# A change to a kernel

A Trainium2 kernel in raw Bass. Each change is traced through the code before it is run; then its result is given, and at the end why.

## The inputs

From the reference program:

~~~python
kernel_name = 'mk_conv_preact_d4_conv_nchw32_r4_dac04b'
~~~

The reference program's inputs, by name, type and shape:

~~~text
x: float32 [16, 32, 64, 64]
L0_conv_weight: float32 [32, 32, 3, 3]
L0_conv_bias: float32 [32]
L1_conv_weight_ih: float32 [96, 96]
L1_conv_bias_ih: float32 [96]
L1_conv_weight_hh: float32 [96, 32]
L1_conv_bias_hh: float32 [96]
L2_conv_w_real: float32 [32, 32, 16, 16]
L2_conv_w_imag: float32 [32, 32, 16, 16]
L3_conv_kernel_re: float32 [32, 32, 64, 33]
L3_conv_kernel_im: float32 [32, 32, 64, 33]
L3_conv_bias: float32 [32, 1, 1]
~~~

## The kernel

This version passes the check below. Parts that the changes do not touch are left out, as marked.

~~~python
import numpy as np
import concourse.bass as bass
from concourse import mybir
from contextlib import ExitStack
F32 = mybir.dt.float32
ALU = mybir.AluOpType
ACT = mybir.ActivationFunctionType
B, C, H, W = 16, 32, 64, 64
HM = 4
H4 = H // HM
P = HM * C
ROWS = H4 * W
KW = W // 2
NYQ = W // 2 + 1
PADK = NYQ + 1
MODES = 16
GB = 4
NG = B // GB
TILE = 2 * HM * B
XT = 2 * B
CHUNK_T = 16
CHUNK = CHUNK_T * XT
NCHUNK = 2 * H * 4 // CHUNK_T
PLANES = 3 * HM * B
EPS = 1e-5
WARM_X, WARM_CONV_NORM, WARM_SCAN_END, WARM_OPERAND, WARM_SQUARES, WARM_NORM = 6, 8, 8, 16, 8, 16
def constants():
# ... lines 28 to 31 left out
    ident = np.eye(P)
    group = np.kron(np.ones((HM, HM)), np.kron(np.eye(C // 2), np.ones((2, 2)))) / (2 * HM)
    fw = np.zeros((2, W, 2, 2, PADK))
    k = np.arange(NYQ)
    at = np.where(k < KW, 8 * (k // 8) + 2 * (k % 4) + (k // 4) % 2, KW)
    for b in range(2):
        fw[b][:, 0, b, at] = cos[:, :NYQ]
        fw[b][:, 1, b, at] = -sin[:, :NYQ]
    fh = np.stack([np.stack([cos, -sin], 1), np.stack([sin, cos], 1)])
    j = np.arange(H)
    row = 4 * (2 * (j // 8) + j % 2) + (j // 2) % 4
    ih = np.stack([np.stack([cos, sin], 1), np.stack([-sin, cos], 1)], 1)[:, :, :, row].reshape(P, P)
    p = np.arange(KW)
    kw = 16 * (p // 16) + 4 * (p % 4) + (p // 4) % 4
    scale = np.where(kw == 0, 0.5, 2.0)[:, None] / (H * W)
    back_r = cos[kw] * scale
    back_i = -sin[kw] * scale
    back_i[0] = 0.5 * (-1.0) ** np.arange(W) / (H * W)
    iw = np.concatenate([np.kron(np.eye(2), back_r), np.kron(np.eye(2), back_i)])
    parts = dict(ident=ident, fw=fw.reshape(P, -1), fh=fh.reshape(P, -1), ih=ih, iw=iw)
    return group.astype(np.float32), {k: v.astype(np.float32) for k, v in parts.items()}
KEPT_COLS = dict(ident=P, ih=P, iw=2 * W)
FORWARD_COLS = dict(fw=4 * PADK, fh=2 * H)
def program(nc, x, conv_w, conv_b, scan_wi, scan_wh, scan_b, w2, w3, w9, out_b, group_d, const_d, out):
    ctx = ExitStack()
    with ctx:
        def sem(name):
            return ctx.enter_context(nc.semaphore(name))
        def sb(name, cols):
            return ctx.enter_context(nc.sbuf_tensor(name, [P, cols], F32))
        image = sb("image", B * ROWS)
        spec = sb("spec", 2 * H * 4 * XT)
        work = sb("work", B * ROWS + 256)
        kept = sb("kept", sum(KEPT_COLS.values()))
        nf = sum(FORWARD_COLS.values())
        matrices = sb("matrices", 2 * H * B + H * B // 2)
        forward_m = matrices[:, 0:nf]
# ... lines 69 to 72 left out
        psum = ctx.enter_context(nc.psum_tensor("psum", [P, 8, 512], F32))
        cm = {}
# ... lines 75 to 80 left out
        def sm(n):
            at[0] += n
            return small[:, at[0] - n:at[0]]
# ... lines 84 to 100 left out
        PADW = W + 2
        upper = [spec[:, i * H4 * PADW:(i + 1) * H4 * PADW] for i in range(2)]
        lower = [spec[:, (2 + i) * H4 * PADW:(3 + i) * H4 * PADW] for i in range(2)]
        HB = B * H4 // 2
        off = 4 * H4 * PADW
        def scan_buf():
            nonlocal off
            off += HB
            return spec[:, off - HB:off]
# ... lines 110 to 113 left out
        def edges_of(h, parity):
            at_ = (2 * parity + h) * HB
            return upper_e[:, at_:at_ + HB], lower_e[:, at_:at_ + HB]
# ... lines 117 to 120 left out
        NBR = B // 2 * (H4 + 1)
# ... lines 122 to 124 left out
        def straddled(h, q, first):
            return straddle[h][q].rearrange("p (b h) -> p b h", h=H4 + 1)[:, :, first:first + H4]
# ... lines 127 to 142 left out
        by_kw = work[:, 8192:12288]
# ... lines 144 to 178 left out
        half2 = sem("half2")
        stat2, sum2, dev2 = sem("stat2"), sem("sum2"), sem("dev2")
        stat3, sum3, dev3 = sem("stat3"), sem("sum3"), sem("dev3")
        diag_zeroed = sem("diag_zeroed")
        l2_pos, l2_pool, l2_neg = sem("l2_pos"), sem("l2_pool"), sem("l2_neg")
        l2_done, l2_moved = sem("l2_done"), sem("l2_moved")
        l2_added, l2_pool_added = sem("l2_added"), sem("l2_pool_added")
        sq_done, sq_summed = sem("sq_done"), sem("sq_summed")
        pos_ready, pos_pool, neg_ready = sem("pos_ready"), sem("pos_pool"), sem("neg_ready")
        mix_done, y_moved = sem("mix_done"), sem("y_moved")
        nyq_moved, sym, sym_pool = sem("nyq_moved"), sem("sym"), sem("sym_pool")
        ystaged = sem("ystaged")
        a_done, a_act, a_dve = sem("a_done"), sem("a_act"), sem("a_dve")
        b_done, b_act, b_dve = sem("b_done"), sem("b_act"), sem("b_dve")
        c_done, image_done = sem("c_done"), sem("image_done")
        stored = sem("stored")
        def steps_mean(n):
            return 1 + n + 2
        def steps_var(n):
            return steps_mean(n) + 3
        def steps_all(n):
            return steps_var(n) + 2
        KGN = steps_all(GB)
        EXTRA0 = steps_all(1) + steps_all(GB - 1) - KGN
        HALF_ADDED = 4 + 15 - 4
        L2_ADDED = 3 + 2 * HALF_ADDED
        STAT3 = 12
        ENERGY = 8.0 / (H * W) ** 2
        ds = bass.ds
        def images(j, n=GB):
            return image[:, ds(j * (GB * ROWS), n * ROWS)]
        def sc0_ready(j, u):
            return steps_all(1) if j is None and u == 0 else EXTRA0 + KGN * (1 if j is None else j + 1)
        def rows_of(buf, u):
            return buf[u % 2].rearrange("p (h w) -> p h w", w=PADW)[:, :, 1:1 + W]
        def source(j, u):
            return image[:, ds(j * (GB * ROWS) + u * ROWS, ROWS)].rearrange("p (h w) -> p h w", w=W)
        def to_cols(op, j, u, cols, *func, **kw_):
            dst = columns.rearrange("p (w b h) -> p w b h", b=B, h=H4)[:, cols, ds(j * GB + u, 1), :] \
                .rearrange("p w o h -> p (o h) w")
            src = image[:, ds(j * (GB * ROWS) + u * ROWS, ROWS)].rearrange("p (h w) -> p h w", w=W)[:, :, cols]
            return op(dst, src, *func, **kw_)
        def to_stage(copy, j, q, *func, rows_=slice(0, H4)):
            src = images(j)[:, q * 2 * ROWS:(q + 1) * 2 * ROWS].rearrange("p (b h w) -> p b h w", b=2, w=W)
            dst = stage[:, q * 2 * ROWS:(q + 1) * 2 * ROWS].rearrange("p (h b w) -> p b h w", b=2, w=W)
            return copy(dst[:, :, rows_], src[:, :, rows_], *func)
        def by_channel(copy, dst, n, *func):
            to = dst.rearrange("p (c m e) -> p m c e", m=P, e=2)[:, 16 * n:16 * n + 16]
            return copy(to, psum[:, n, :].rearrange("p (m c e) -> p m c e", m=16, e=2), *func)
        def to_by_h(copy, k, q, ri, *func):
            banks, chans = (2, 3) if k < 5 else (1, 2)
            at_ = (2 * k + 4) % 8
            src = psum[H * q:H * q + H, at_:at_ + banks, 0:4 * PADK * chans] \
                .rearrange("p n (c r m e) -> p n c r m e", c=chans, r=2, e=2)[:, :, :, ri]
            dst = by_h[H * ri:H * ri + H, :].rearrange("p (q m c e) -> p q m c e", q=2, c=C, e=2) \
                [:, q, :, 6 * k:6 * k + banks * chans].rearrange("p m (n c) e -> p n c m e", n=banks)
            return copy(dst, src, *func)
        def to_spectrum(copy, j, n, *func):
            if n < 8:
                g, t = n // 4, n % 4
                src = psum[:, n, :].rearrange("p (b r k) -> p k r b", b=GB, r=2)
                dst = spec[:, :].rearrange("p (g k t r b) -> p g t k r b", g=2, k=H, t=4, r=2)
                dst = dst[:, g, t, :, :, ds(j * GB, GB)]
            else:
                src = psum[:, 0, 0:2 * 16 * GB].rearrange("p (b r k) -> p b r k", b=GB, r=2)
                dst = spec9.rearrange("p (k r b) -> p b r k", k=16, r=2)[:, ds(j * GB, GB)]
            return copy(dst, src, *func)
        rstd_bank = psum[:, 5, 256:256 + B]
        def positive(multiply, slot, m, columns_, dev):
            src = columns_[C * m:C * m + C, :].rearrange("p (t r b) -> p t r b", r=2, b=B)
            dst = diag[slot][C * m:C * m + C, :].rearrange("p (t k q b) -> p t k q b", k=3, q=4, b=B)[:, :, 1:3, m, :]
            scale = dev[C * m:C * m + C, :].unsqueeze(1).unsqueeze(1).broadcast_to([C, CHUNK_T, 2, B])
            return multiply(dst, src, scale, ALU.mult)
        def negated(multiply, slot, m, columns_, dev):
            src = columns_[C * m:C * m + C, :].rearrange("p (t r b) -> p t r b", r=2, b=B)[:, :, 1]
            dst = diag[slot][C * m:C * m + C, :].rearrange("p (t k q b) -> p t k q b", k=3, q=4, b=B)[:, :, 0, m, :]
            scale = dev[C * m:C * m + C, :].unsqueeze(1).broadcast_to([C, CHUNK_T, B])
            return multiply(dst, src, scale, ALU.mult)
        def negative(activation, slot, m):
            d = diag[slot][C * m:C * m + C, :].rearrange("p (t k q b) -> p t k q b", k=3, q=HM, b=B)
            return activation(d[:, :, 0, m, :], d[:, :, 2, m, :], ACT.Copy, scale=-1.0)
        def chunk(c):
            return spec[:, ds(c * CHUNK, CHUNK)]
        def low_result(t, m, half):
            return psum[C * t:C * t + C, 2 * half:2 * half + 2, :] \
                .rearrange("p n (k r q b) -> p (n k) r q b", k=4, r=2, q=4)[:, :, :, m, :]
        def low_copy(m, half):
            return l2_copy[C * m:C * m + C, half * CHUNK // 2:(half + 1) * CHUNK // 2] \
                .rearrange("p (k r b) -> p k r b", r=2, b=B)
        def add_low(add, t, m, half):
            res = low_copy(m, half) if t == 3 else low_result(t, m, half)
            low = spec[C * m:C * m + C, 2 * half * CHUNK:2 * (half + 1) * CHUNK] \
                .rearrange("p (k t r b) -> p k t r b", t=4, r=2, b=B)[:, :, t]
            return add(low, low, res, ALU.add)
        ON_POOL = [(3, m) for m in range(HM)]
        def symmetrise_step(add, ri, half_b, t_buf, k):
            part = slice(half_b * (B // 2), (half_b + 1) * (B // 2))
            y0 = spec[0:C, 0:H * 4 * XT].rearrange("p (k r q b) -> p k r q b", r=2, q=4, b=B)[:, :, ri, 0, part]
            n32 = nyq[0:C, :].rearrange("p (r k b) -> p r k b", r=2, b=B)[:, 1 - ri, :, part]
            ts = t_buf[0:C, :].rearrange("p (k b) -> p k b", b=B // 2)
            back_ = slice(H - 1, 0, -1)
            mirror = ALU.add if ri == 0 else ALU.subtract
            if k == 0:
                return add(ts[:, 1:H], y0[:, 1:H], y0[:, back_], mirror)
            if k == 1:
                return add(ts[:, 0:1], y0[:, 0:1], y0[:, 0:1], mirror)
            if k == 2:
                return add(ts, ts, n32, ALU.subtract if ri == 0 else ALU.add)
            if k == 3:
                return add(y0[:, 1:H], ts[:, 1:H], n32[:, back_], ALU.add)
            return add(y0[:, 0:1], ts[:, 0:1], n32[:, 0:1], ALU.add)
        BY_ACT, BY_DVE = (0, 1, 3, 4, 6, 7), (2, 5)
        T_ORDER = (4, 6, 0, 2, 5, 7, 1, 3)
        def to_kw(copy, k, x_, ri, *func):
            src = psum[H * x_:H * x_ + H, 2 * k:2 * k + 2, :].rearrange("p n (o r h e) -> p (n o) r h e", o=4, r=2, e=2)[:, :, ri]
            dst = by_kw[H * ri:H * ri + H, :].rearrange("p (x h o e) -> p x o h e", x=2, o=C, e=2)[:, x_, 8 * k:8 * k + 8]
            return copy(dst, src, *func)
        block = ctx.enter_context(nc.Block())
        @block.sync
        def _(sp):
            for u in range(GB):
                sp.dma_start(image[:, u * ROWS:(u + 1) * ROWS], x[:, u * ROWS:(u + 1) * ROWS]).then_inc(x_first[u], 16)
            sp.wait_ge(conv_w_in, 16 * 6)
            for j in range(1, NG):
                sp.dma_start(images(j), x[:, j * GB * ROWS:(j + 1) * GB * ROWS]).then_inc(x_in[j], 16)
            sp.wait_ge(scan_zeroed, 1)
            sv = scan_m[:, :].rearrange("p (k m) -> p k m", m=P)
            for hi in range(HM):
                lo, up = max(0, hi - 1), min(HM, hi + 2)
                sp.dma_start(sv[C * hi:C * hi + C, 0:3, C * lo:C * up],
                             scan_wi[:, :, C * (lo - hi + 1):C * (up - hi + 1)]).then_inc(scan_w_in, 16)
# ... lines 310 to 312 left out
            sp.dma_start(sv[0:C, 0:3, P - C:P], scan_wi[:, :, 0:C]).then_inc(scan_w_in, 16)
            sp.dma_start(kept[:, :], const_d[:, 0:sum(KEPT_COLS.values())]).then_inc(const_in, 16)
            sp.dma_start(forward_m, const_d[:, sum(KEPT_COLS.values()):]).then_inc(const_in, 16)
            SIDES = ((upper_e, slice(0, P // 2)), (lower_e, slice(P // 2, P)))
            def first_current(h):
                for e, q in SIDES:
                    sp.dma_start(e[q, 2 * HB + h * HB:2 * HB + (h + 1) * HB],
                                 columns[q, 2 * HB + h * HB:2 * HB + (h + 1) * HB]).then_inc(cur_first[h], 16)
            def current(w, parity):
                for e, q in SIDES:
                    sp.dma_start(e[q, parity * 2 * HB:(parity + 1) * 2 * HB],
                                 columns[q, ds(w * (2 * HB), 2 * HB)]).then_inc(cur_in[parity], 16)
# ... lines 325 to 338 left out
            current(W - 1, 1)
            sp.wait_ge(state_ready[0], W)
            sp.wait_ge(state_ready[1], W)
            sp.dma_start(w2_m, w2).then_inc(w2_in, 16)
            for i in range(4):
                sp.wait_ge(l2_done, i + 1)
                sp.dma_start(w3_m[i], w3[:, i * 1024:(i + 1) * 1024]).then_inc(w3_in[i], 16)
            sp.wait_ge(mix_done, 1)
            sp.dma_start(w3_m[0], w9).then_inc(w3_in[0], 16)
            with sp.Fori(1, NCHUNK // 4) as q:
                for i in range(4):
                    sp.wait_ge(mix_done, q * 4 + (i - 2))
                    slot = (i + 1) % 4
                    sp.dma_start(w3_m[slot], w3[:, ds(q * 4096 + i * 1024, 1024)]).then_inc(w3_in[slot], 16)
            with sp.Fori(0, NG - 1) as j:
                sp.wait_ge(image_done, j * 16 + 16)
                sp.dma_start(out[:, ds(j * (GB * ROWS), GB * ROWS)], images(j)).then_inc(stored, 16)
            last = (NG - 1) * GB * ROWS
            for i in range(4):
                sp.wait_ge(image_done, (NG - 1) * 16 + 4 * (i + 1))
                band = [t[:, last:last + GB * ROWS].rearrange("p (b i m) -> p b i m", b=GB, i=4)[:, :, i] for t in (out, image)]
                sp.dma_start(band[0], band[1]).then_inc(stored, 16)
            sp.wait_ge(stored, 16 * (NG + 3))
        @block.gpsimd
        def _(pool):
            pool.dma_start(group_m[:, :], group_d).then_inc(group_in, 16)
            for hm in range(HM):
                q = slice(C * hm, C * hm + C)
                pool.dma_start(bias_c[q, :], conv_b).then_inc(conv_b_in, 16)
            for hm in range(HM):
                q = slice(C * hm, C * hm + C)
                pool.dma_start(bias_o[q, :], out_b).then_inc(small_in, 16)
                pool.dma_start(bias_s[q, :], scan_b).then_inc(small_in, 16)
            nc.gpsimd.memset(scan_m[:, :], 0.0).then_inc(scan_zeroed, 1)
            def normalise_parts(j, u, first=False):
                pool.wait_ge(stat0, sc0_ready(None if first else j, u))
                if not (first and u < 2):
                    pool.wait_ge(conv_done, j * 8 + 2 * (u - 1))
# ... lines 377 to 394 left out
            def add_state(h, w):
                col = image[:, h * (B // 2 * ROWS):(h + 1) * (B // 2 * ROWS)] \
                    .rearrange("p (n w) -> p n w", w=W)[:, :, ds(w, 1)]
                nc.gpsimd.tensor_tensor(col, col, state[h].unsqueeze(2), ALU.add).then_inc(added[h], 1)
            def scan_step(h, w):
                pool.wait_ge(mix_ready[h], w)
                pool.wait_ge(keep_ready[h], w)
                of = [t[h][ROWS_01].rearrange("p (b h) -> p b h", h=H4) for t in (mix, keep)]
                nc.gpsimd.tensor_tensor(straddled(h, ROWS_01, 0), *of, ALU.subtract).then_inc(lower_ready[h], 1)
                pool.wait_ge(state_ready[h], w + 1)
                add_state(h, w)
# ... lines 406 to 435 left out
            for half in range(2):
                pool.wait_ge(l2_moved, HM * (half + 1))
                pool.wait_ge(sq_done, 2 * half + 3)
                for i, (t, m) in enumerate(ON_POOL):
                    pool.wait_ge(*((l2_pool_added, half * HM + i) if i or half else (l2_pool, 8)))
                    add_low(nc.gpsimd.tensor_tensor, t, m, half).then_inc(l2_pool_added, 1)
            pool.wait_ge(l2_pool_added, HM * 2)
# ... lines 443 to 480 left out
        def _(pe):
# ... lines 482 to 484 left out
            def keep_warm(n, data):
                for _ in range(n):
                    mm(psum[:, 4, 0:P], data, data, start=True, stop=True)
            def sum0_of(lo, n, need):
                pe.wait_ge(stat0, need)
                mm(psum[:, 7, 2 * lo:2 * (lo + n)], group_m[:, :], mv0[:, 2 * lo:2 * (lo + n)],
                   start=True, stop=True).then_inc(sum0, 1)
            def sum1_of(lo, n, need):
                pe.wait_ge(stat1, need)
                mm(psum[:, 6, 2 * lo:2 * (lo + n)], group_m[:, :], mv1[:, 2 * lo:2 * (lo + n)],
                   start=True, stop=True).then_inc(sum1, 1)
# ... lines 496 to 535 left out
            QUARTERS = [slice(C * hm, C * hm + C) for hm in range(HM)]
            def from_state(h, g, starts=False):
                moving = (straddled(h, slice(0, P), 0), state[h], state[h], straddled(h, slice(0, P), 1))
                for hm in (1, 2, 0, 3):
                    last = mm(psum[QUARTERS[hm], 4 * h + g, 0:HB], sv[:, g, QUARTERS[hm]], moving[hm],
                              start=starts, stop=True)
                return last
            def from_column(h, g, parity, stops=False):
                up, lo = edges_of(h, parity)
                for q, e in zip(QUARTERS, (up, up, lo, lo)):
                    last = mm(psum[q, 4 * h + g, 0:HB], sv[:, 3 + g, q], e, start=True, stop=stops)
                return last
# ... lines 548 to 585 left out
            def transposes(j, first=False):
                for n in range(8):
                    if first and n % 2 == 0 and n < 4:
                        pe.wait_ge(staged[0], 1 + n // 2)
                    elif n % 4 == 0:
                        pe.wait_ge(staged[n // 4], j + (2 if n == 0 else 1))
                    if not first and n % 2 == 0:
                        pe.wait_ge(w_act, j * 12 + (n - 6))
# ... lines 594 to 596 left out
                        last = nc.tensor.transpose(psum[:, n, P * i:P * i + P], sg[:, n // 4, h4, :, :], cm["ident"])
                    last.then_inc(t_done, 1)
            def over_w(j, first):
                pe.wait_ge(t_act, j * 6 + 6)
                pe.wait_ge(t_dve, j * 2 + 2)
                for k in range(6):
# ... lines 603 to 613 left out
                    last.then_inc(w_done, 1)
            def over_h(j, last_group=False):
                pe.wait_ge(w_act, j * 12 + 12)
                pe.wait_ge(w_dve, j * 12 + 12)
                for n in range(8):
                    if not last_group:
                        if n in BY_DVE:
                            pe.wait_ge(t_dve, j * 2 + (3 + BY_DVE.index(n)))
                        else:
                            pe.wait_ge(t_act, j * 6 + (7 + BY_ACT.index(n)))
                    for b in range(GB):
                        last = mm(psum[:, n, 2 * H * b:2 * H * b + 2 * H], bh[:, b, n % 2, 4 * (n // 2):4 * (n // 2) + 4], cm["fh"],
                                  start=True, stop=True)
                    last.then_inc(h_done, 1)
                if last_group:
                    pe.wait_ge(h_act, j * 6 + 2)
                    pe.wait_ge(stat2, B + 2)
                    mm(psum[:, 1, 0:2 * B], group_m, mv, start=True, stop=True).then_inc(sum2, 1)
                pe.wait_ge(h_act, j * 6 + 1)
                fh = cm["fh"].rearrange("p (r k) -> p r k", r=2)
# ... lines 634 to 648 left out
            def tiles(weights, planes, bank, done, starts=True):
                wt = weights.rearrange("p (t r o) -> p t r o", r=2, o=C)
                pl = planes.rearrange("p (t m) -> p t m", m=PLANES)
                for k in range(CHUNK_T // 4):
                    for r, from_, to in ((0, 64, 192), (1, 0, 128)):
                        for q in range(4):
                            o = psum[C * q:C * q + C, bank, TILE * k:TILE * k + TILE]
                            t = 4 * k + q
                            last = mm(o, wt[:, t, r, :], pl[:, t, from_:to], start=starts and k == 0 and r == 0,
                                      stop=r == 1, skip_group_check=True)
                last.then_inc(done, 1)
            def sum_squares(s_):
                pe.wait_ge(sq_done, s_ + 2 + s_ // 4)
                mm(psum[:, 6 + s_ // 4, :], group_m, squares[s_], start=s_ % 4 == 0, stop=s_ % 4 == 3
                   ).then_inc(sq_summed, 1)
# ... lines 664 to 673 left out
            pe.wait_ge(stat3, 1)
            mm(psum[:, 5, 0:B], group_m, delta, start=True, stop=True).then_inc(sum3, 1)
            for s_ in range(4, 8):
                if s_ == 6:
# ... lines 678 to 680 left out
            def mix(s_, slot, bank, weights_in, y_needed, starts=True):
                pe.wait_ge(w3_in[slot], weights_in)
                pe.wait_ge(pos_ready, s_ * 3 + 3)
                pe.wait_ge(pos_pool, s_ * 2 + 2)
                pe.wait_ge(neg_ready, s_ * 3 + 3)
                if y_needed is not None:
                    pe.wait_ge(y_moved, y_needed)
                tiles(w3_m[slot], diag[slot], bank, mix_done, starts)
# ... lines 689 to 695 left out
            ys = ystage.rearrange("p (g k r q b) -> p g k r q b", g=2, k=H, r=2, q=4)
            kh = by_kh.rearrange("p (o m e) -> p m o e", m=P, e=2)
            kwv = by_kw.rearrange("p (x h m e) -> p x h e m", x=2, m=P, e=2)
            def back_transposes(j, first):
                if first:
                    src = spec[:, :].rearrange("p (g k r q b) -> p g k r q b", g=2, k=H, r=2, q=4)
                    pe.wait_ge(nyq_moved, 8)
                    pe.wait_ge(sym, 10)
                    pe.wait_ge(sym_pool, 10)
                else:
                    src = ys
                    pe.wait_ge(ystaged, j + 1)
                for i_, n in enumerate(T_ORDER if first else range(8)):
                    if first and i_ == 2:
                        pe.wait_ge(y_moved, NCHUNK)
                    if not first and n % 2 == 0:
                        pe.wait_ge(b_act, j * 8 + (n - 6))
                        pe.wait_ge(b_dve, j * 8 + (n - 6))
                    b, g = n // 2, n % 2
                    for i in range(4):
                        last = nc.tensor.transpose(psum[:, n, P * i:P * i + P], src[:, g, :, :, i, b], cm["ident"])
                    last.then_inc(a_done, 1)
            def back(j, first, last_group=False):
                pe.wait_ge(a_act, j * 6 + 6)
                pe.wait_ge(a_dve, j * 2 + 2)
                for n in range(8):
                    if not first:
                        pe.wait_ge(image_done, j * 16 + (2 * n - 14))
                    for i in range(4):
                        last = mm(psum[:, n, P * i:P * i + P], kh[:, :, 2 * n + i // 2, i % 2], cm["ih"],
                                  start=True, stop=True)
                    last.then_inc(b_done, 1)
                if not last_group:
                    back_transposes(j + 1, False)
                pe.wait_ge(b_act, j * 8 + 8)
                pe.wait_ge(b_dve, j * 8 + 8)
                for n in range(8):
                    if not last_group:
                        if n in BY_DVE:
                            pe.wait_ge(a_dve, j * 2 + (3 + BY_DVE.index(n)))
                        else:
                            pe.wait_ge(a_act, j * 6 + (7 + BY_ACT.index(n)))
                    for i in range(2):
                        for x_ in range(2):
                            at_ = 256 * i + 128 * x_
                            last = mm(psum[:, n, at_:at_ + 128], kwv[:, x_, n, i], cm["iw"], start=True, stop=True)
                    last.then_inc(c_done, 1)
            back_transposes(0, True)
            back(0, True)
            with pe.Fori(1, NG - 1) as j:
                back(j, False)
            back(NG - 1, False, True)
        @block.scalar
        def _(act):
            a = nc.scalar.activation
            def deviation(d, v_, lo, n, stat_sem, need, dev_sem):
                act.wait_ge(stat_sem, need)
                a(d[:, lo:lo + n], v_[:, lo:lo + n], ACT.Sqrt, bias=eps_c).then_inc(dev_sem, 1)
            def normalise(j, u, first=False):
                act.wait_ge(stat0, sc0_ready(None if first else j, u))
                if not (first and u < 2):
                    act.wait_ge(conv_done, j * 8 + 2 * (u - 1))
                up, lo, x_ = rows_of(upper, u), rows_of(lower, u), source(j, u)
                for to, of, q in ((up, x_, slice(0, P - C)), (lo, x_, slice(2 * C, P))):
                    a(to[q], of[q], ACT.Identity, scale=sc0[j % 2][q, u:u + 1], bias=sh0[j % 2][q, u:u + 1]).then_inc(norm_act, 1)
            def to_columns(j, images_):
                for u in images_:
                    to_cols(a, j, u, slice(0, W), ACT.Identity, scale=sc1[:, u:u + 1],
                            bias=sh1[:, u:u + 1]).then_inc(columns_ready, 1)
# ... lines 765 to 800 left out
            for row, o in ((C, slice(P // 2, P)), (2 * C, slice(0, P // 2))):
                a(sv[row:row + C, 3:7, o], turned[row:row + C, :, o], ACT.Copy).then_inc(bias_written, 1)
            conv_group(NG - 1, False, True)
            before = (NG - 1) * KGN
# ... lines 805 to 814 left out
            def state_edges(h, w):
                act.wait_ge(state_ready[h], w + 1)
                a(straddled(h, ROWS_23, 1), state[h][ROWS_23].rearrange("p (b h) -> p b h", h=H4),
                  ACT.Copy).then_inc(sedge_ready[h], 1)
            def reset_gate(h, w):
                act.wait_ge(r_sum[h], w)
                a(gr[h], psum[:, 4 * h, 0:HB], ACT.Sigmoid).then_inc(r_gate[h], 1)
            def update_gate(h, w):
                act.wait_ge(z_sum[h], w)
                a(gz[h], psum[:, 4 * h + 1, 0:HB], ACT.Sigmoid).then_inc(z_gate[h], 1)
            def candidate(h, w):
                act.wait_ge(pre_ready[h], w)
                a(gn[h], pre2[h], ACT.Tanh).then_inc(n_gate[h], 1)
            def scan_step(w):
                reset_gate(0, w)
                update_gate(0, w)
                state_edges(1, w - 1)
                candidate(0, w)
                reset_gate(1, w)
                update_gate(1, w)
                state_edges(0, w)
                candidate(1, w)
# ... lines 837 to 844 left out
            for i in range(2):
                to_stage(a, 0, 0, ACT.Copy, rows_=slice(8 * i, 8 * i + 8)).then_inc(staged[0], 1)
            act.wait_ge(added[1], W)
            def move_by_w(j):
                for i, n in enumerate(BY_ACT):
                    act.wait_ge(t_done, j * 8 + (n + 1))
                    by_channel(a, by_w, n, ACT.Copy).then_inc(t_act, 1)
            def forward(j, last_group=False):
                for k in range(6):
                    act.wait_ge(w_done, j * 6 + (k + 1))
                    for ri in range(2):
                        to_by_h(a, k, 0, ri, ACT.Copy).then_inc(w_act, 1)
                if not last_group:
                    move_by_w(j + 1)
                else:
                    a(primed, eps_c, ACT.Sqrt).then_inc(table_in, 1)
                for n in (0, 1, 2, 4, 6, 8):
                    act.wait_ge(h_done, j * 9 + (n + 1))
                    to_spectrum(a, j, n, ACT.Copy).then_inc(h_act, 1)
                    if last_group and n == 8:
                        act.wait_ge(stat2, B + 5)
                        a(rstd_in[:, 0:B], var[:, 0:B], ACT.Sqrt, bias=eps_c).then_inc(dev2, 1)
            move_by_w(0)
            act.wait_ge(t_done, 8)
            to_stage(a, 1, 1, ACT.Copy).then_inc(staged[1], 1)
            with act.Fori(0, NG - 1) as j:
                forward(j)
            forward(NG - 1, True)
            def square(s_):
                if s_ >= 6:
                    act.wait_ge(sq_summed, s_ - 1)
                buf = squares[s_]
                a(buf, chunk(s_ % 4), ACT.Square).then_inc(sq_done, 1)
                if s_ % 4 == 0:
                    act.wait_ge(sq_done, s_ + 1 + s_ // 4)
                    a(buf[0:C, 0:B], buf[0:C, 0:B], ACT.Copy, scale=0.5).then_inc(sq_done, 1)
            act.wait_ge(h_dve, 3 * NG)
            act.wait_ge(stat2, B + 10)
# ... lines 883 to 889 left out
            for half in range(2):
                act.wait_ge(l2_done, 2 * half + 2)
                for m in range(HM):
                    a(low_copy(m, half), low_result(3, m, half), ACT.Copy).then_inc(l2_moved, 1)
            for half in range(2):
                act.wait_ge(l2_added, 3 + HALF_ADDED * (half + 1))
# ... lines 896 to 900 left out
            def negatives(s_, slot):
                for m in range(3):
                    act.wait_ge(pos_ready, s_ * 3 + (m + 1))
                    negative(a, slot, m).then_inc(neg_ready, 1)
            def move_y(c, i, need):
                act.wait_ge(mix_done, need)
                a(chunk(c), psum[:, i, :], ACT.Copy).then_inc(y_moved, 1)
            def move_nyquist(t):
                src = psum[C * t:C * t + C, 4, :].rearrange("p (k r q b) -> p r q k b", k=4, r=2, q=4)
                dst = nyq[0:C, :].rearrange("p (r q k t b) -> p r q k t b", r=2, q=4, k=4, b=B)
                for ri in range(2):
                    a(dst[:, ri, :, :, t], src[:, ri], ACT.Copy).then_inc(nyq_moved, 1)
            def full(q, with_nyquist=False):
                for i in range(4):
                    if with_nyquist:
                        move_nyquist(i)
                    negatives(q * 4 + (i + 1), (i + 1) % 4)
                    if i == 0:
                        move_y(q * 4 - 1, 3, q * 4 + 1)
                    else:
                        move_y(q * 4 + (i - 1), i - 1, q * 4 + (i + 1))
# ... lines 922 to 925 left out
            act.wait_ge(mix_done, 1)
            negatives(4, 0)
            with act.Fori(1, NCHUNK // 8 - 1) as q:
                full(q)
            full(NCHUNK // 8 - 1, with_nyquist=True)
            with act.Fori(NCHUNK // 8, NCHUNK // 4) as q:
                full(q)
            move_y(NCHUNK - 1, 3, NCHUNK + 1)
            def move_transposes(j, order):
                for i, n in enumerate(order):
                    if i in BY_ACT:
                        act.wait_ge(a_done, j * 8 + (i + 1))
                        by_channel(a, by_kh, n, ACT.Copy).then_inc(a_act, 1)
            def move_kh(j):
                for k in range(4):
                    act.wait_ge(b_done, j * 8 + (2 * k + 2))
                    for ri in range(2):
                        to_kw(a, k, 0, ri, ACT.Copy).then_inc(b_act, 1)
            yv = ystage.rearrange("p (n b) -> p n b", b=GB)
            sv_ = spec[:, :].rearrange("p (n b) -> p n b", b=B)
            move_transposes(0, T_ORDER)
            a(yv[:, 0:512], sv_[:, 0:512, GB:2 * GB], ACT.Copy).then_inc(ystaged, 1)
            with act.Fori(0, NG - 1) as j:
                move_kh(j)
                move_transposes(j + 1, range(8))
            move_kh(NG - 1)
        @block.vector
        def _(dve):
            v = nc.vector
            def chain(norm, lo, n, base):
                half_sem, stat_sem, sum_sem, dev_sem, bnv, mv_, gs_, sq_, var_, dev_in, bank, scale, shifted = norm
                cols = slice(lo, lo + n)
                m = mv_.rearrange("p (u k) -> p u k", k=2)[:, cols]
                g = gs_.rearrange("p (u k) -> p u k", k=2)[:, cols]
                q = sq_[:, cols]
                count = [0]
                def step(ins):
                    count[0] += 1
                    ins.then_inc(stat_sem, 1)
                def settle():
                    dve.wait_ge(stat_sem, base + count[0])
                def to_mean(halves):
                    dve.wait_ge(half_sem, halves)
                    step(v.memset(q, 0.0))
                    for u in range(lo, lo + n):
                        step(v.bn_aggr(mv_[:, 2 * u:2 * u + 2], bnv[:, 12 * u:12 * u + 12]))
                    settle()
                    step(v.tensor_tensor(q, m[:, :, 0], m[:, :, 0], ALU.mult))
                    settle()
                    step(v.tensor_tensor(m[:, :, 1], m[:, :, 1], q, ALU.add))
                    assert count[0] == steps_mean(n)
                def to_var(sums):
                    dve.wait_ge(sum_sem, sums)
                    step(v.tensor_copy(gs_[:, 2 * lo:2 * (lo + n)], psum[:, bank, 2 * lo:2 * (lo + n)]))
                    settle()
                    step(v.tensor_tensor(q, g[:, :, 0], g[:, :, 0], ALU.mult))
                    settle()
                    step(v.tensor_tensor(var_[:, cols], g[:, :, 1], q, ALU.subtract))
                    assert count[0] == steps_var(n)
                def to_scale(devs):
                    dve.wait_ge(dev_sem, devs)
                    step(v.reciprocal(scale[:, cols], dev_in[:, cols]))
                    settle()
                    step(v.scalar_tensor_tensor(out=shifted[:, cols], in0=g[:, :, 0], scalar=-1.0, in1=scale[:, cols],
                                                op0=ALU.mult, op1=ALU.mult))
                    settle()
                    assert count[0] == steps_all(n)
# ... lines 993 to 995 left out
            def half_stats(bnv, half_sem, j, u, halves=(0, 1)):
                for k in [2 * u + half for half in halves]:
                    at_ = 6 * (k % 8)
                    v.bn_stats(bnv[:, at_:at_ + 6],
                               image[:, ds(j * (GB * ROWS) + 512 * k, 512)]).then_inc(half_sem, 1)
            def add_conv(j, u, halves=(0, 1)):
                for half in halves:
                    dve.wait_ge(conv_done, j * 8 + (2 * u + half + 1))
                    part = image[:, ds(j * (GB * ROWS) + (2 * u + half) * 512, 512)]
                    v.scalar_tensor_tensor(out=part, in0=psum[:, (2 * u + half) % 4, :], scalar=bias_c[:, 0:1],
                                           in1=part, op0=ALU.add, op1=ALU.add).then_inc(conv_added, 1)
            def conv_group(j, first, last):
                before1 = chain(norm1, 0, GB, (j - 1) * KGN) if not first else None
# ... lines 1009 to 1119 left out
            def step2(ins):
                n2[0] += 1
                ins.then_inc(stat2, 1)
            def settle2():
                dve.wait_ge(stat2, n2[0])
            m16 = mv.rearrange("p (b k) -> p b k", k=2)
            g16 = gs.rearrange("p (b k) -> p b k", k=2)
            def mean_of_all():
                dve.wait_ge(half2, 32)
                for b in range(B):
                    step2(v.bn_aggr(mv[:, 2 * b:2 * b + 2], bn[:, 12 * b:12 * b + 12]))
                settle2()
                step2(v.tensor_tensor(sq, m16[:, :, 0], m16[:, :, 0], ALU.mult))
                settle2()
                step2(v.tensor_tensor(m16[:, :, 1], m16[:, :, 1], sq, ALU.add))
                assert n2[0] == B + 2
            def variance_of_all():
                dve.wait_ge(sum2, 1)
                step2(v.tensor_copy(gs, psum[:, 1, 0:2 * B]))
                settle2()
                step2(v.tensor_tensor(sq, g16[:, :, 0], g16[:, :, 0], ALU.mult))
                settle2()
                step2(v.tensor_tensor(var, g16[:, :, 1], sq, ALU.subtract))
                assert n2[0] == B + 5
            def move_by_w(j):
                for n in BY_DVE:
                    dve.wait_ge(t_done, j * 8 + (n + 1))
                    by_channel(v.tensor_copy, by_w, n).then_inc(t_dve, 1)
            def forward(j, last_group=False):
                for k in range(6):
                    dve.wait_ge(w_done, j * 6 + (k + 1))
                    for ri in range(2):
                        to_by_h(v.tensor_copy, k, 1, ri).then_inc(w_dve, 1)
                if not last_group:
                    move_by_w(j + 1)
# ... lines 1155 to 1213 left out
            def step3(ins):
                n3[0] += 1
                ins.then_inc(stat3, 1)
            def settle3():
                dve.wait_ge(stat3, n3[0])
# ... lines 1219 to 1243 left out
            def positives(s_, slot, columns_, need):
                if need is not None:
                    dve.wait_ge(mix_done, need)
                for m in range(3):
                    positive(v.tensor_tensor, slot, m, columns_, rstd_bank).then_inc(pos_ready, 1)
            def full(q):
                for i in range(4):
                    positives(None, (i + 1) % 4, chunk(q * 4 + i), q * 4 + (i - 2))
            def symmetrise(ri, half_b, before):
                for k in range(5):
                    if k >= 2:
                        dve.wait_ge(sym, before + min(k, 3))
                    symmetrise_step(v.tensor_tensor, ri, half_b, t_sum, k).then_inc(sym, 1)
                dve.wait_ge(sym, before + 5)
            dve.wait_ge(diag_zeroed, 4)
# ... lines 1259 to 1262 left out
                full(q)
            dve.wait_ge(nyq_moved, 8)
            dve.wait_ge(y_moved, NCHUNK // 2)
            for i in range(3):
                if i < 2:
                    symmetrise(0, i, 5 * i)
                full(NCHUNK // 8 + 1 + i)
            def move_transposes(j, order):
                for i, n in enumerate(order):
                    if i in BY_DVE:
                        dve.wait_ge(a_done, j * 8 + (i + 1))
                        by_channel(v.tensor_copy, by_kh, n).then_inc(a_dve, 1)
            def move_kh(j):
                for k in range(4):
                    dve.wait_ge(b_done, j * 8 + (2 * k + 2))
                    for ri in range(2):
                        to_kw(v.tensor_copy, k, 1, ri).then_inc(b_dve, 1)
            def add_result(j):
                for n in range(8):
                    dve.wait_ge(c_done, j * 8 + (n + 1))
                    for i in range(2):
                        part = images(j).rearrange("p (b h w) -> p h b w", b=GB, w=W)[:, 2 * n + i]
                        res = psum[:, n, 256 * i:256 * i + 256].rearrange("p (b w) -> p b w", b=GB)
                        v.scalar_tensor_tensor(out=part, in0=res, scalar=bias_o[:, 0:1], in1=part,
                                               op0=ALU.add, op1=ALU.add).then_inc(image_done, 1)
            yv = ystage.rearrange("p (n b) -> p n b", b=GB)
            sv_ = spec[:, :].rearrange("p (n b) -> p n b", b=B)
            move_transposes(0, T_ORDER)
            dve.wait_ge(y_moved, NCHUNK)
            v.tensor_copy(yv[:, 512:1024], sv_[:, 512:1024, GB:2 * GB]).then_inc(ystaged, 1)
            with dve.Fori(0, NG - 1) as j:
                move_kh(j)
                move_transposes(j + 1, range(8))
                add_result(j)
            move_kh(NG - 1)
            add_result(NG - 1)
def kernel(x, L0_conv_weight, L0_conv_bias, L1_conv_weight_ih, L1_conv_bias_ih, L1_conv_weight_hh,
           L1_conv_bias_hh, L2_conv_w_real, L2_conv_w_imag, L3_conv_kernel_re, L3_conv_kernel_im, L3_conv_bias):
    import concourse.bacc as bacc
    from concourse.bass_utils import run_bass_kernel_spmd
    def rows(a, n=P):
        return np.ascontiguousarray(a).reshape(n, -1)
# ... lines 1305 to 1321 left out
    args = [nc.dram_tensor(f"{n}_dram", a.shape, F32, kind="ExternalInput").ap() for n, a in arrays.items()]
    args.append(nc.dram_tensor("out_dram", [P, B * ROWS], F32, kind="ExternalOutput").ap())
# ... lines 1324 to 1328 left out
~~~

## The check

Each version is built for the chip and then run in the instruction-level simulator with its race detector on. The run must end, and the outputs must be finite and agree with the reference within bounds. A version can fail by a data race, a semaphore race, a deadlock, NaN or inf, wrong values, a read of memory that it has not written, or a refusal by the build. The simulator fills memory that was never written with NaN and refuses most reads of bytes that still belong to an earlier tile.

## Change 1, to the kernel above

~~~diff
--- before.py
+++ after.py
@@ -47,10 +47,10 @@
     back_r = cos[kw] * scale
     back_i = -sin[kw] * scale
     back_i[0] = 0.5 * (-1.0) ** np.arange(W) / (H * W)
-    iw = np.concatenate([np.kron(np.eye(2), back_r), np.kron(np.eye(2), back_i)])
+    iw = np.tile(np.concatenate([back_r, back_i]), (2, 1))
     parts = dict(ident=ident, fw=fw.reshape(P, -1), fh=fh.reshape(P, -1), ih=ih, iw=iw)
     return group.astype(np.float32), {k: v.astype(np.float32) for k, v in parts.items()}
-KEPT_COLS = dict(ident=P, ih=P, iw=2 * W)
+KEPT_COLS = dict(ident=P, ih=P, iw=W)
 FORWARD_COLS = dict(fw=4 * PADK, fh=2 * H)
 def program(nc, x, conv_w, conv_b, scan_wi, scan_wh, scan_b, w2, w3, w9, out_b, group_d, const_d, out):
     ctx = ExitStack()
@@ -191,6 +191,7 @@
         a_done, a_act, a_dve = sem("a_done"), sem("a_act"), sem("a_dve")
         b_done, b_act, b_dve = sem("b_done"), sem("b_act"), sem("b_dve")
         c_done, image_done = sem("c_done"), sem("image_done")
+        kw_begun = sem("kw_begun")
         stored = sem("stored")
         def steps_mean(n):
             return 1 + n + 2
@@ -289,9 +290,9 @@
             return add(y0[:, 0:1], ts[:, 0:1], n32[:, 0:1], ALU.add)
         BY_ACT, BY_DVE = (0, 1, 3, 4, 6, 7), (2, 5)
         T_ORDER = (4, 6, 0, 2, 5, 7, 1, 3)
-        def to_kw(copy, k, x_, ri, *func):
-            src = psum[H * x_:H * x_ + H, 2 * k:2 * k + 2, :].rearrange("p n (o r h e) -> p (n o) r h e", o=4, r=2, e=2)[:, :, ri]
-            dst = by_kw[H * ri:H * ri + H, :].rearrange("p (x h o e) -> p x o h e", x=2, o=C, e=2)[:, x_, 8 * k:8 * k + 8]
+        def to_kw(copy, k, x_, *func):
+            src = psum[:, 2 * k:2 * k + 2, :].rearrange("p n (o x h e) -> p (n o) x h e", o=4, x=2, e=2)[:, :, x_]
+            dst = by_kw.rearrange("p (x h o e) -> p x o h e", x=2, o=C, e=2)[:, x_, 8 * k:8 * k + 8]
             return copy(dst, src, *func)
         block = ctx.enter_context(nc.Block())
         @block.sync
@@ -351,11 +352,11 @@
                     slot = (i + 1) % 4
                     sp.dma_start(w3_m[slot], w3[:, ds(q * 4096 + i * 1024, 1024)]).then_inc(w3_in[slot], 16)
             with sp.Fori(0, NG - 1) as j:
-                sp.wait_ge(image_done, j * 16 + 16)
+                sp.wait_ge(image_done, j * 8 + 8)
                 sp.dma_start(out[:, ds(j * (GB * ROWS), GB * ROWS)], images(j)).then_inc(stored, 16)
             last = (NG - 1) * GB * ROWS
             for i in range(4):
-                sp.wait_ge(image_done, (NG - 1) * 16 + 4 * (i + 1))
+                sp.wait_ge(image_done, (NG - 1) * 8 + 2 * (i + 1))
                 band = [t[:, last:last + GB * ROWS].rearrange("p (b i m) -> p b i m", b=GB, i=4)[:, :, i] for t in (out, image)]
                 sp.dma_start(band[0], band[1]).then_inc(stored, 16)
             sp.wait_ge(stored, 16 * (NG + 3))
@@ -709,37 +710,55 @@
                     if first and i_ == 2:
                         pe.wait_ge(y_moved, NCHUNK)
                     if not first and n % 2 == 0:
-                        pe.wait_ge(b_act, j * 8 + (n - 6))
-                        pe.wait_ge(b_dve, j * 8 + (n - 6))
+                        pe.wait_ge(b_act, j * 4 + (n // 2 - 3))
+                        pe.wait_ge(b_dve, j * 4 + (n // 2 - 3))
                     b, g = n // 2, n % 2
                     for i in range(4):
                         last = nc.tensor.transpose(psum[:, n, P * i:P * i + P], src[:, g, :, :, i, b], cm["ident"])
                     last.then_inc(a_done, 1)
+            def over_kh(n, i):
+                for x_ in range(2):
+                    for q in range(4):
+                        at_ = 2 * H * i + H * x_
+                        b_, r = 2 * x_ + q // 2, q % 2
+                        last = mm(psum[KW * q:KW * q + KW, n, at_:at_ + H], kh[:, KW * b_:KW * b_ + KW, 2 * n + i // 2, i % 2],
+                                  cm["ih"][:, H * r:H * r + H], start=True, stop=True)
+                return last
+            def over_kw(n, i, x_):
+                at_ = W * (4 * x_ + 2 * (n % 2) + i)
+                for b_ in range(2):
+                    rows_ = slice(H * b_, H * b_ + H)
+                    for o in (slice(0, P // 2), slice(P // 2, P)):
+                        last = mm(psum[o, n - n % 2 + b_, at_:at_ + W], kwv[rows_, x_, n, i, o], cm["iw"][rows_],
+                                  start=True, stop=True)
+                return last
             def back(j, first, last_group=False):
                 pe.wait_ge(a_act, j * 6 + 6)
                 pe.wait_ge(a_dve, j * 2 + 2)
                 for n in range(8):
-                    if not first:
-                        pe.wait_ge(image_done, j * 16 + (2 * n - 14))
+                    if not first and n % 2 == 0:
+                        pe.wait_ge(image_done, j * 8 + (n - 6))
                     for i in range(4):
-                        last = mm(psum[:, n, P * i:P * i + P], kh[:, :, 2 * n + i // 2, i % 2], cm["ih"],
-                                  start=True, stop=True)
+                        last = over_kh(n, i)
                     last.then_inc(b_done, 1)
                 if not last_group:
                     back_transposes(j + 1, False)
-                pe.wait_ge(b_act, j * 8 + 8)
-                pe.wait_ge(b_dve, j * 8 + 8)
+                pe.wait_ge(b_act, j * 4 + 4)
+                pe.wait_ge(b_dve, j * 4 + 4)
                 for n in range(8):
-                    if not last_group:
-                        if n in BY_DVE:
-                            pe.wait_ge(a_dve, j * 2 + (3 + BY_DVE.index(n)))
-                        else:
-                            pe.wait_ge(a_act, j * 6 + (7 + BY_ACT.index(n)))
+                    if not last_group and n % 2 == 0:
+                        for k in (n, n + 1):
+                            if k in BY_DVE:
+                                pe.wait_ge(a_dve, j * 2 + (3 + BY_DVE.index(k)))
+                            else:
+                                pe.wait_ge(a_act, j * 6 + (7 + BY_ACT.index(k)))
+                    if n % 2 == 0:
+                        pe.sem_inc(kw_begun, 1)
                     for i in range(2):
                         for x_ in range(2):
-                            at_ = 256 * i + 128 * x_
-                            last = mm(psum[:, n, at_:at_ + 128], kwv[:, x_, n, i], cm["iw"], start=True, stop=True)
-                    last.then_inc(c_done, 1)
+                            last = over_kw(n, i, x_)
+                    if n % 2 == 1:
+                        last.then_inc(c_done, 1)
             back_transposes(0, True)
             back(0, True)
             with pe.Fori(1, NG - 1) as j:
@@ -939,8 +958,7 @@
             def move_kh(j):
                 for k in range(4):
                     act.wait_ge(b_done, j * 8 + (2 * k + 2))
-                    for ri in range(2):
-                        to_kw(a, k, 0, ri, ACT.Copy).then_inc(b_act, 1)
+                    to_kw(a, k, 0, ACT.Copy).then_inc(b_act, 1)
             yv = ystage.rearrange("p (n b) -> p n b", b=GB)
             sv_ = spec[:, :].rearrange("p (n b) -> p n b", b=B)
             move_transposes(0, T_ORDER)
@@ -1275,14 +1293,13 @@
             def move_kh(j):
                 for k in range(4):
                     dve.wait_ge(b_done, j * 8 + (2 * k + 2))
-                    for ri in range(2):
-                        to_kw(v.tensor_copy, k, 1, ri).then_inc(b_dve, 1)
+                    to_kw(v.tensor_copy, k, 1).then_inc(b_dve, 1)
             def add_result(j):
-                for n in range(8):
-                    dve.wait_ge(c_done, j * 8 + (n + 1))
-                    for i in range(2):
-                        part = images(j).rearrange("p (b h w) -> p h b w", b=GB, w=W)[:, 2 * n + i]
-                        res = psum[:, n, 256 * i:256 * i + 256].rearrange("p (b w) -> p b w", b=GB)
+                for k in range(4):
+                    dve.wait_ge(c_done, j * 4 + (k + 1))
+                    for b_ in range(2):
+                        part = images(j).rearrange("p (x b h w) -> p b h x w", x=2, b=2, w=4 * W)[:, b_, k]
+                        res = psum[:, 2 * k + b_, :].rearrange("p (x w) -> p x w", x=2)
                         v.scalar_tensor_tensor(out=part, in0=res, scalar=bias_o[:, 0:1], in1=part,
                                                op0=ALU.add, op1=ALU.add).then_inc(image_done, 1)
             yv = ystage.rearrange("p (n b) -> p n b", b=GB)
~~~

### Trace

1. The hunks in order:
 - `iw` becomes [back_r; back_i] tiled twice, 128 x 64. `KEPT_COLS` gives it W columns.
 - New semaphore `kw_begun`.
 - `to_kw` loses `ri`, spans all partitions of banks 2k and 2k+1, and selects x_ on the free axis.
 - Sync: `image_done` counts become 8 per group and 2 per band.
 - PE: `back_transposes` waits 4 per group on b_act/b_dve. New `over_kh` and `over_kw`. `back` waits once per bank pair, `sem_inc(kw_begun)`, c_done once per pair.
 - ACT and DVE: `move_kh` makes one copy per k. `add_result` loops over k and b_.

2. Constant layout. back_r and back_i are 32 x 64 each; the tile gives rows 64*b' + 32*r + kw. `kept` shrinks from 384 to 320 columns. `sp.dma_start(kept[:, :], const_d[:, 0:sum(KEPT_COLS.values())])` and the forward DMA use the same sum. The packing of const_d and the building of `cm` are left out. Nothing printed fixes iw at 2*W any longer.

3. What does `over_kh` write? `kh` is (o m e) -> p m o e with m = 32*b + kw position. For n=0, i=0, x_=0: q=0 takes b=0, real; q=1 b=0, imaginary; q=2 b=1, real; q=3 b=1, imaginary. x_=1 takes b=2 and 3. `cm["ih"]` columns are (output part, h), so 64r:64r+64 selects the part. The result lies at partition 64b' + 32r + kw, column 128i + 64x + s. For n=7, i=3 the kh index is [15, 1], channel 31. K=128, M=32, N=64, with output partitions starting at 0, 32, 64, 96: legal column tiles. All four column tiles of one row tile write one bank, which the Trainium skill (PSUM page) permits on disjoint partitions.

4. Does `start=True` spoil an earlier result? It clears has_written bits, not data, and each matmul here is a complete product with `stop=True`. Nothing accumulates later, so no partial sum is lost.

5. `to_kw`. Source column is 128o + 64x + 2h + e, matching `(o x h e)` with o=4, x=2, h=32. Merging (n o) works because 4*128 = 512. Source [128, 8, 32, 2]; destination `(x h o e)` sliced to [128, 8, 32, 2]. For k=3 the channels are 24..31. Together x_=0 and x_=1 over k=0..3 fill all 4096 columns of `by_kw`. The two engines write disjoint halves, columns 0:2048 and 2048:4096.

6. Do the two engines collide on PSUM? Previously ACT read partitions 0..63 and DVE 64..127. Now both wait for `b_done, j * 8 + (2 * k + 2)` and then read banks 2k and 2k+1 on all four quadrants, ACT on x=0 columns and DVE on x=1 columns. Nothing orders them. The Trainium skill (PSUM page) says two different engines on one bank and quadrant collide on the chip even when both read disjoint columns. As data it is read against read, so no byte depends on the order. Whether the simulator's detector counts this as a bank conflict is not shown. This remains an open risk.

7. `over_kw`. `kwv[rows_, x_, n, i, o]` is [64, 64] with step 2, and `cm["iw"][rows_]` is [64, 64] on the same partitions, 0 or 64. K holds r and kw of one b', so each product is complete. Output is partitions 0..63 or 64..127 of bank n - n%2 + b_, columns 64*(4x + 2(n%2) + i). n=0, i=0, x=0: banks 0 and 1, columns 0..63. n=1, i=1, x=1: at_ = 448, ends at 512. n=7: banks 6 and 7. Each bank is filled once.

8. Do the two row tiles meet in one bank? Row tile 0 (b_=0) writes only even banks and row tile 64 (b_=1) only odd ones. The expression `n - n % 2 + b_` rules out the row-tile collision.

9. Free banks before over_kw. At n=0 both banks 0 and 1 are written, so both must be clear of the next group's transposes. The loop `for k in (n, n + 1)` waits a_act 6j+7 and 6j+8; at n=2, a_dve 2j+3 and a_act 6j+9; at n=4, a_act 6j+10 and a_dve 2j+4; at n=6, a_act 6j+11 and 6j+12. In the last group, b_act and b_dve 4j+4 show that every over_kh bank has been read.

10. `back_transposes(j+1)` waits 4(j+1) + n/2 - 3 = 4j + n/2 + 1. For n=0 that is 4j+1: the copy k=0 covers banks 0 and 1. For n=6 it is 4j+4. ACT and DVE each add exactly 4 per group.

11. `over_kh` of group j waits image_done 8j + n - 6 at even n. j=1, n=0: 2, both b_ adds of k=0. j=1, n=6: 8. j=3, n=6: 24. The odd bank of a pair is covered by the same wait, since each k reads 2k and 2k+1.

12. c_done rises at n=1, 3, 5, 7, hence 4j+k+1 for DVE. The matmuls complete in program order by the Trainium skill (TensorE page), so the last one vouches for both banks. Group 3 ends at 16 = 4*3+3+1.

13. SBUF reuse. `move_kh(j+1)` overwrites `by_kw` after b_done of group j+1, which follows every over_kw of group j on PE. `by_kh` is overwritten after a_done of transposes issued behind all over_kh(j) matmuls. The reads of `by_kw` follow the full b_act/b_dve waits.

14. `add_result`. `part` views 4096 columns as x=2, b=2, h=4, w=256, indexed [b_, k], giving [128, 2, 256]: rows 4k..4k+3 of images 2x+b_. The column from step 7 within x is 64*(2(n%2)+i)+w, row 4k + 2(n%2)+i. They agree. `res` is [128, 2, 256]. The partition of each result is 32*hh + channel as before, because m of kwv is unchanged. DVE has one tensor input in PSUM.

15. Output DMA: whole groups wait 8j+8. The last group's band i holds rows 4i..4i+3 of all images and waits 24 + 2(i+1), exactly after k=i.

16. `kw_begun` rises 4 per group to 16. No printed wait reads it, so no wait can be met wrongly or hang. It only stands between the waits and the first tiled matmul.

17. Weighing. The arithmetic, layouts, semaphore counts and reuse orders all close. The riskiest new access is the simultaneous ACT and DVE read of banks 2k and 2k+1 in `to_kw`. It cannot change data by ordering, and its writes are separated by `[:, x_, 8 * k:8 * k + 8]`. If the detector models read-read bank conflicts, the first failure would be B, at the first `move_kh(0)`. The forecast is a pass, with that single risk kept.

Verdict before the run: it passes the check (chance of passing: 66 in 100).

### Result

The version failed with a data race.

~~~text
PsumBankConflict: PSUM bank conflict (core 0): Activation READ(psum) and the earlier DVE READ(psum) both use PSUM bank 0, partitions 0-31, and nothing orders them: the earlier instruction is DVE instruction #1172 and engine Activation is only synchronized with DVE instructions through #1170.
Prior Instruction I-5865 : DVE TensorCopy wait:S[b_done]>=R[DVE_tmp_5862] out=[dt.float32@work_set+10240:[[16640, 128], [2, 8], [64, 32], [1, 2]]] in=[dt.float32@psum_set+64:[[4096, 128], [128, 8], [1, 64]]]  update:S[b_dve]++1
Current Instruction I-4701 : ACT Activation wait:S[b_done]>=R[Activation_tmp_4698] out=[dt.float32@work_set+8192:[[16640, 128], [2, 8], [64, 32], [1, 2]]] in=[dt.float32@psum_set:[[4096, 128], [128, 8], [1, 64]], 0, 1, 0] func=ActivationFunctionType.Copy  update:S[b_act]++1
~~~

## Trying a fix

Step 6 found this fault: the message's `b_act` and `b_dve` copies are `to_kw` at k=0, both reading bank 0, DVE from column 64. A repair must give each engine its own bank; `to_kw` alone can do so, with every count kept.

~~~diff
--- before.py
+++ after.py
@@ -291,7 +291,7 @@
         BY_ACT, BY_DVE = (0, 1, 3, 4, 6, 7), (2, 5)
         T_ORDER = (4, 6, 0, 2, 5, 7, 1, 3)
-        def to_kw(copy, k, x_, *func):
-            src = psum[:, 2 * k:2 * k + 2, :].rearrange("p n (o x h e) -> p (n o) x h e", o=4, x=2, e=2)[:, :, x_]
-            dst = by_kw.rearrange("p (x h o e) -> p x o h e", x=2, o=C, e=2)[:, x_, 8 * k:8 * k + 8]
+        def to_kw(copy, k, b_, *func):
+            src = psum[:, 2 * k + b_, :].rearrange("p (o y e) -> p o y e", o=4, e=2)
+            dst = by_kw.rearrange("p (y o e) -> p o y e", o=C, e=2)[:, 8 * k + 4 * b_:8 * k + 4 * b_ + 4]
             return copy(dst, src, *func)
         block = ctx.enter_context(nc.Block())
~~~

ACT reads bank 2k and DVE bank 2k+1, so they never share one. With y = 32x + h, both views are [128, 4, 64, 2], and the eight copies fill all 4096 columns once. The PE waits already require both semaphores before either bank is reused or `by_kw` is read. New risks are the interleaved but disjoint writes to `by_kw`, and a fault in the tiled matmuls that the first stop hid. A pass is likely. Chance of passing: 86 in 100.

The patched version passed the check.

The run confirms that giving ACT bank 2k and DVE bank 2k + 1 clears the conflict and keeps the outputs within bounds; the patched version was not run on a chip. Separate banks are one repair and not the only one, as the word "must" above has it: a split by quadrant, as before the change, or a semaphore that orders the two reads also meets the rule. The patch cures the fault and adds no order: every semaphore count and the whole tiled scheme stay. `move_kh` on ACT still waits for `2 * k + 2`, though bank 2k is complete at `2 * k + 1`.

## Why change 1 failed

The rule that decides the case is in the Trainium skill (PSUM page): two engines must be ordered per bank and 32-partition quadrant, reads against reads and disjoint columns included. Before the change, `psum[H * x_:H * x_ + H, ...]` kept ACT on partitions 0-63 and DVE on 64-127, so they shared banks but no quadrant.

A chip would be harmed if the reads overlap in time, which the common `b_done` wait makes likely: the skill's page reports `PSUM_COLLISION` and mostly wrong data for a ScalarE read together with a VectorE read.

The trace in hindsight. Step 6 found the right pair, banks and rule, then let it go: "As data it is read against read, so no byte depends on the order. Whether the simulator's detector counts this as a bank conflict is not shown." The check as printed names a data race and not a bank conflict, so the doubt about the detector was fair, but the rule quoted in the same step already made the pair a fault. The PSUM page says that colliding reads mostly get wrong data, so the first sentence is false for the chip.

Step 17 repeats the error with "It cannot change data by ordering" and counts the conflict as a mere risk. The separate writes through `[:, x_, 8 * k:8 * k + 8]` concern SBUF and do nothing for the PSUM reads. The patched version keeps the common wait and separates the reads by bank alone.

The recounts of semaphore values, bank order and layouts in steps 7 to 15 hold.

To carry over. When a change turns a partition split of a PSUM read between ScalarE and VectorE into a column split, list bank and quadrant for both engines. Reads of one bank and quadrant by these two engines with nothing to order them are a fault even at disjoint columns.
